# A change to a kernel

A Trainium2 kernel in raw Bass. Each change is traced through the code before it is run; then its result is given, and at the end why.

## The inputs

From the reference program:

~~~python
kernel_name = 'mk_perceiver_d2_seqx_r8_c82c2b'
~~~

The reference program's inputs, by name, type and shape:

~~~text
x: float32 [128, 32, 128]
ctx_768: float32 [128, 257, 96]
L0_xattn_Wq: float32 [128, 1024]
L0_xattn_Wk: float32 [96, 1024]
L0_xattn_Wv: float32 [96, 1024]
L0_xattn_Wo: float32 [1024, 128]
L0_xattn_bo: float32 [128]
L0_attn_Wq: float32 [128, 16, 64]
L0_attn_Wk: float32 [128, 16, 64]
L0_attn_Wv: float32 [128, 16, 64]
L0_attn_Wo: float32 [16, 64, 128]
L0_attn_proj: float32 [64, 64]
L0_attn_W1: float32 [128, 512]
L0_attn_b1: float32 [512]
L0_attn_W2: float32 [512, 128]
L0_attn_b2: float32 [128]
L0_attn_ln1_g: float32 [128]
L0_attn_ln1_b: float32 [128]
L0_attn_ln2_g: float32 [128]
L0_attn_ln2_b: float32 [128]
L0_ffn_gate_w: float32 [8, 128]
L0_ffn_w1: float32 [8, 128, 128]
L0_ffn_b1: float32 [8, 128]
L0_ffn_w2: float32 [8, 128, 128]
L0_ffn_b2: float32 [8, 128]
L0_ffn_w3: float32 [8, 128, 128]
L0_ffn_b3: float32 [8, 128]
L0_ffn_sw1: float32 [256, 128]
L0_ffn_sw2: float32 [256, 128]
L0_ffn_sw3: float32 [128, 256]
L1_xattn_q_w: float32 [128, 128]
L1_xattn_q_b: float32 [128]
L1_xattn_kv_w: float32 [96, 256]
L1_xattn_kv_b: float32 [256]
L1_xattn_proj_w: float32 [128, 128]
L1_xattn_proj_b: float32 [128]
L1_attn_Wq: float32 [128, 128]
L1_attn_Wk: float32 [128, 128]
L1_attn_Wv: float32 [128, 128]
L1_attn_Wo: float32 [128, 128]
L1_attn_bo: float32 [128]
L1_ffn_gate_w: float32 [32, 128]
L1_ffn_expert_gate: float32 [32, 64, 128]
L1_ffn_expert_up: float32 [32, 64, 128]
L1_ffn_expert_down: float32 [32, 128, 64]
L1_ffn_shared_gate_w: float32 [64, 128]
L1_ffn_shared_up_w: float32 [64, 128]
L1_ffn_shared_down_w: float32 [128, 64]
~~~

## The kernel

This version passes the check below. Parts that the changes do not touch are left out, as marked.

~~~python
from contextlib import ExitStack
import numpy as np
import concourse.bass as bass
from concourse import mybir
F32 = mybir.dt.float32
F32R = mybir.dt.float32r
ACT = mybir.ActivationFunctionType
ALU = mybir.AluOpType
AX = mybir.AxisListType
B, N, D = 128, 32, 128
P = 128
T = B * N // P
SEQ = P // N
C, CA = 96, 97
NK = 257
H = 16
# ... lines 17 to 24 left out
E0, E1 = 8, 32
# ... lines 26 to 31 left out
        sb = lambda n, s: ctx.enter_context(nc.sbuf_tensor(n, s, F32))
# ... lines 33 to 41 left out
        self.ps = ctx.enter_context(nc.psum_tensor("ps", [P, 8, 512], F32))
    def sem(self, name):
        self.sems.append(self.nc.alloc_semaphore(name))
        return self.sems[-1]
# ... lines 46 to 78 left out
def stage_xattn(nc, k, w, ctx_q, ctx_k, ctx_l, last_mask, scratch, next_loads, x_dram, ident):
    name = "l0"
    with ExitStack() as ctx:
        sb = lambda n, s: ctx.enter_context(nc.sbuf_tensor(f"{name}_{n}", s, F32))
        sem = lambda n: k.sem(f"{name}_{n}")
        ps = k.ps
# ... lines 85 to 114 left out
        S_B, W_B = 0, 4
        Q_B, Y_B, X_B = S_B, W_B, W_B + 1
# ... lines 117 to 126 left out
        counted, next_in, lp_ok, lp_set, lt_ok = sem("counted"), sem("next_in"), sem("lp_ok"), sem("lp_set"), sem("lt_ok")
# ... lines 128 to 140 left out
        def _(sp):
# ... lines 142 to 180 left out
            for t in range(2, early_tiles):
                load_next(t, t % 2)
                for dst, src in next_loads[few * (t - 2):few * (t - 1)]:
                    sp.dma_start(dst[:], src).then_inc(next_in, 16)
# ... lines 185 to 187 left out
            sp.wait_ge(next_in, 16 * len(next_loads))
        @block.tensor
        def _(pe):
            def turn_x(t):
                pe.wait_ge(xn_ok, t + 1)
                nc.tensor.transpose(ps[:, X_B, 0:P], xn[:, :], k.ident[:, :]).then_inc(xt_mm, 1)
# ... lines 194 to 332 left out
        def _(dve):
            def turned(t):
                dve.wait_ge(xt_mm, t + 1)
                nc.vector.tensor_copy(xnT[:, :], ps[:, X_B, 0:P]).then_inc(xt_sb, 1)
# ... lines 337 to 492 left out
        def _(pool):
            def normal(u, b, j, again):
# ... lines 495 to 497 left out
                nc.gpsimd.tensor_tensor(pn[:, b % 2, :, :], probs[:, b % 2, :, 0:NK - 1],
                                        rden[:, b, :, None].to_broadcast([P, HG, NK - 1]), ALU.mult).then_inc(norm_ok, 1)
                nc.gpsimd.tensor_tensor(last_p[:, j, HG * b:HG * b + HG], probs[:, b % 2, :, NK - 1], rden[:, b, :],
                                        ALU.mult).then_inc(lp_ok, 1)
            def spread_last(t, j):
                pool.wait_ge(lt_ok, t + 1)
                nc.gpsimd.tensor_tensor(last_bd[:, j, :, :], last_pT[:, None, :].to_broadcast([P, SEQ, N]),
                                        last_m[:, :, None].to_broadcast([P, SEQ, N]), ALU.mult).then_inc(last_ok, 1)
# ... lines 506 to 515 left out
def heads_weights(nc, ctx, w, ctx_t, ctx_l, last_mask):
    sizes = {"ka": [CA, D], "va": [CA, D], "wq": [P, D], "wo": [P, D], "hm4": [P, HG], "head_mask": [P, H], "qb": [P, 1]}
    sb = lambda n, size: ctx.enter_context(nc.sbuf_tensor(f"l1_{n}", size, F32))
    bufs = {n: sb(n, size) for n, size in sizes.items()}
# ... lines 520 to 525 stand in the diff
    with ExitStack() as ctx:
        sb = lambda n, s: ctx.enter_context(nc.sbuf_tensor(f"{name}_{n}", s, F32))
        sem = lambda n: k.sem(f"{name}_{n}")
        ps = k.ps
        scale = DH1 ** -0.5
        ka, va, wq, wo, hm4, hm, qb, ctxl, last_m, ctxT = [bufs[n] for n in (
            "ka", "va", "wq", "wo", "hm4", "head_mask", "qb", "ctxl", "last_m", "ctxT")]
# ... lines 533 to 537 left out
        K_W, V_AT = NK - 1, NK
        kv = sb("kv", [P, 2, SEQ, 2 * NK])
# ... lines 540 to 550 left out
        S_B, T_B, KV_B, O_B = 0, 4, 6, 7
# ... lines 552 to 558 left out
        cleared, lp_set, w_out, lw_in, next_in = sem("cleared"), sem("lp_set"), sem("w_out"), sem("lw_in"), sem("next_in")
# ... lines 560 to 570 left out
        def _(sp):
# ... lines 572 to 588 left out
            for dst, src in next_loads:
                sp.dma_start(dst[:], src).then_inc(next_in, 16)
# ... lines 591 to 594 left out
            sp.wait_ge(next_in, 16 * len(next_loads))
# ... lines 596 to 711 left out
        def _(dve):
# ... lines 713 to 765 left out
            nc.vector.tensor_tensor(wohm[:, :, :], wo[:, None, :].to_broadcast([P, H, D]),
                                    hm[:, :, None].to_broadcast([P, H, D]), ALU.mult).then_inc(masked, 1)
# ... lines 768 to 779 left out
        def _(act):
# ... lines 781 to 783 left out
            def turned(t):
                act.wait_ge(xt_mm, t + 1)
                nc.scalar.copy(xnT[:, :], ps[:, T_B, X_AT:X_AT + P]).then_inc(xt_sb, 1)
# ... lines 787 to 796 left out
            def store_kv(v, b, j):
                act.wait_ge(kv_mm, v + 1)
                both = kv[:, j, b, 0:2 * NK].rearrange("p (a c) -> p a c", c=NK)[:, :, 0:K_W]
                nc.scalar.copy(both, ps[:, KV_B, :].rearrange("p (a c) -> p a c", a=2)).then_inc(kv_sb, 1)
            def store_o(v, b, j):
                act.wait_ge(o_mm, v + 1)
                nc.scalar.copy(oT[:, j, :, b, :], ps[:, O_B, 0:P].rearrange("p (h n) -> p h n", h=HG)).then_inc(o_sb, 1)
# ... lines 804 to 820 left out
            nc.scalar.copy(vlast[:, :], ps[:, T_B + 1, 0:B]).then_inc(v_ok, 1)
            act.wait_ge(made, 2)
            nc.scalar.copy(klast[:, :], ps[:, O_B, 0:B]).then_inc(v_ok, 1)
# ... lines 824 to 838 left out
        def _(pool):
            def last_keys(t, j):
                nc.gpsimd.tensor_copy(kv[:, j, :, K_W:NK], klast[:, bass.ds(SEQ * t, SEQ)][:, :, None]).then_inc(kl_ok, 1)
            def spread(t, j):
                pool.wait_ge(q_sb, t + 1)
                shape = [P, SEQ, HG, N]
                nc.gpsimd.tensor_tensor(qbd[:, j, :, :, :],
                                        qT[:, :].rearrange("p (b n) -> p b n", b=SEQ)[:, :, None, :].to_broadcast(shape),
                                        hm4[:, None, :, None].to_broadcast(shape), ALU.mult).then_inc(qbd_ok, 1)
# ... lines 848 to 854 left out
            def spread_last(t):
                pool.wait_ge(lt_ok, t + 1)
                nc.gpsimd.tensor_tensor(last_bd[:, :, :], last_pT[:, None, :].to_broadcast([P, SEQ, N]),
                                        last_m[:, :, None].to_broadcast([P, SEQ, N]), ALU.mult).then_inc(last_ok, 1)
# ... lines 859 to 874 left out
def performer_weights(nc, ctx, w):
# ... lines 876 to 879 left out
    bufs = {n: ctx.enter_context(nc.sbuf_tensor(f"enc_{n}", size, F32)) for n, size in sizes.items()}
    return bufs, [(bufs[n], w[n]) for n in sizes]
def stage_performer(nc, k, bufs, kept):
    dn = float(DH0) ** -0.25
    with ExitStack() as ctx:
        sb = lambda n, s: ctx.enter_context(nc.sbuf_tensor(f"enc_{n}", s, F32))
        ps = k.ps
# ... lines 887 to 890 left out
        with ExitStack() as att:
            sb = lambda n, s: att.enter_context(nc.sbuf_tensor(f"enc_{n}", s, F32))
            sbr = lambda n, s: att.enter_context(nc.sbuf_tensor(f"enc_{n}", s, F32R))
# ... lines 894 to 896 left out
            xs = sbr("xs", [P, T, 2, P])
            shift = sb("shift", [P, T])
            W_Q, W_DQ, W_K, W_DK, W_V = range(5)
            NG = T // 4
# ... lines 901 to 917 left out
            ones, allmax = sb("ones", [1, P]), sb("allmax", [1, 1])
# ... lines 919 to 921 left out
            NH = len(held)
            stored, back = [sem(f"stored{n}") for n in range(NH)], [sem(f"back{n}") for n in range(2)]
# ... lines 924 to 928 left out
            X_B, PAIRS = 6, (0, 4, 2)
# ... lines 930 to 935 left out
            heads = lambda ap: ap.rearrange("p (h d) -> p h d", h=H)
# ... lines 937 to 1088 left out
            def _(act):
# ... lines 1090 to 1139 left out
                def turned(g):
# ... lines 1141 to 1143 left out
                    nc.scalar.copy(xf[:, g % 2, :], ps[:, X_B + g % 2, :]).then_inc(xf_ok, 1)
# ... lines 1145 to 1167 left out
            def _(dve):
                def diagonal(out, sq, ready, done, t):
                    dve.wait_ge(ready, t + 1)
                    nc.vector.tensor_reduce(out[:, :], heads(sq[:, :]), AX.X, ALU.add).then_inc(done, 1)
                def largest_q(t):
                    dve.wait_ge(dq_mm, t + 1)
                    nc.vector.tensor_reduce(mx[:, :], heads(both(BC)), AX.X, ALU.max).then_inc(mx_ok, 1)
# ... lines 1175 to 1177 left out
                def exponent_q(t, j):
                    dve.wait_ge(cc_ok, t + 1)
                    nc.vector.tensor_tensor(heads(eq[:, j, :]), heads(both(BC)),
                                            cc[:, :, None].to_broadcast([P, H, DH0]), ALU.subtract).then_inc(sub_ok, 1)
                def exponent_k(t, j, turns):
                    dve.wait_ge(back[j], 16 * turns)
                    dve.wait_ge(dk_ok, t + 1)
                    nc.vector.tensor_tensor(heads(ek[:, :]), heads(dash[:, j, :]),
                                            dk[:, :, None].to_broadcast([P, H, DH0]), ALU.subtract).then_inc(subk_ok, 1)
                def softened(t):
# ... lines 1188 to 1192 left out
                    nc.vector.tensor_tensor(by_par(pr[:, :, :]), s_all,
                                            by_par(rden[:, :, None]).to_broadcast([P, 2, 8, N]), ALU.mult).then_inc(p_ok, 1)
# ... lines 1195 to 1233 left out
                nc.vector.memset(ones[:, :], 1.0).then_inc(one_ok, 1)
# ... lines 1235 to 1255 left out
            def _(pool):
# ... lines 1257 to 1268 left out
                def halve_weights(n, w, src):
                    nc.gpsimd.tensor_copy(wide[:, 2 * w, :], src[:, :]).then_inc(halves, 1)
# ... lines 1271 to 1278 left out
        with ExitStack() as net:
            sb = lambda n, s: net.enter_context(nc.sbuf_tensor(f"net_{n}", s, F32))
            sem = lambda n: k.sem(f"net_{n}")
            PART = 4
            NG = T // PART
            w1g, cols = sb("w1g", [P, FF]), bufs["cols"]
            up_bias, down_bias, b1p = sb("up_bias", [P, NF]), sb("down_bias", [P, NF]), sb("b1p", [P, NF])
            ones = sb("ones", [P, P])
# ... lines 1287 to 1290 left out
            f4, neg_half, part = sb("f4", [P, 2, PART, D]), sb("neg_half", [P, PART]), sb("part", [P, 5, PART])
# ... lines 1292 to 1296 left out
            T_B, U_B, Y_B = 0, 2, 6
# ... lines 1298 to 1303 left out
            def _(pe):
# ... lines 1305 to 1309 left out
                def up(g, j, c, reused):
                    if reused:
                        pe.wait_ge(h_ok, NF * g + c - NF + 1)
                    nc.tensor.matmul(ps[:, U_B + c, :], w1g[:, c * P:c * P + P], nT[:, j, :], start=True,
                                     stop=True).then_inc(up_mm, 1)
# ... lines 1315 to 1354 left out
            def _(dve):
                nc.vector.memset(ones[:, :], 1.0).then_inc(set_ok, 1)
# ... lines 1357 to 1380 left out
                def variances(g):
# ... lines 1382 to 1388 left out
                    nc.vector.tensor_tensor(part[:, 2, :], col(2), col(5), ALU.add).then_inc(p_ok, 1)
# ... lines 1390 to 1433 left out
            def _(act):
# ... lines 1435 to 1444 left out
                def turned(g, j):
                    act.wait_ge(tr_mm, g + 1)
                    nc.scalar.copy(nT[:, j, :], ps[:, T_B + j, :]).then_inc(tr_ok, 1)
# ... lines 1448 to 1477 left out
            def _(pool):
                wide = [P, PART, D]
                def base(g, j):
                    pool.wait_ge(n_ok, PART * g + PART)
                    r, xs = part_of(res, g), part_of(k.x, g)
# ... lines 1483 to 1486 left out
                    nc.gpsimd.tensor_tensor(r, r, row[:, None, :].to_broadcast(wide), ALU.add).then_inc(base_ok, 1)
                    nc.gpsimd.tensor_tensor(xs, xs, rows[:, 4:5, :].to_broadcast(wide), ALU.add).then_inc(xb_ok, 1)
# ... lines 1489 to 1501 left out
                def added(g, j):
                    pool.wait_ge(fa_ok, g + 1)
                    n, xs = f4[:, j, :, :], part_of(k.x, g)
                    nc.gpsimd.tensor_tensor(n, n, rows[:, 3:4, :].to_broadcast(wide), ALU.mult).then_inc(g_ok, 1)
                    pool.wait_ge(g_ok, g + 1)
                    pool.wait_ge(xb_ok, g + 1)
                    nc.gpsimd.tensor_tensor(xs, n, xs, ALU.add).then_inc(x_ok, 1)
# ... lines 1509 to 1515 left out
def ranked_mask(nc, dve, count, s, gt, eq, lower, mask, n, keep, base):
# ... lines 1517 to 1521 left out
    nc.vector.tensor_tensor(eq, eq, lower[:, None, :, :].to_broadcast(shape), ALU.mult).then_inc(count, 1)
# ... lines 1523 to 1529 left out
def router_logits(nc, k, ctx, name, gate, gate_in, n_experts, logits, sb, sem):
    xn, xnT = sb("xn_r", [P, 2, D]), sb("xnT_r", [P, 2, P])
    xn_ok, xt_mm, xt_sb, lg_mm = sem("xn_ok_r"), sem("xt_mm_r"), sem("xt_sb_r"), sem("lg_mm")
    ps = k.ps
# ... lines 1534 to 1549 left out
    def scalar(act):
        with act.Fori(0, T // 2) as i:
            for j in range(2):
                act.wait_ge(xt_mm, 2 * i + j + 3)
# ... lines 1554 to 1560 stand in the diff
    with ExitStack() as ctx:
        sb = lambda n, s: ctx.enter_context(nc.sbuf_tensor(f"m0_{n}", s, F32))
        sbr = lambda n, s: ctx.enter_context(nc.sbuf_tensor(f"m0_{n}", s, F32R))
        sem = lambda n: k.sem(f"m0_{n}")
        ps = k.ps
        gate, lower = sb("gate", [P, E0]), sb("lower", [P, E0, E0])
        w1, w2, w3 = sb("w1", [P, ED]), sb("w2", [P, ED]), sb("w3", [P, ED])
        bcols = sb("bcols", [P, 3, E0])
        sw12, sw3 = sb("sw12", [P, 4 * P]), sb("sw3", [P, 2, D])
        wide = sbr("wide", [P, 4, ED])
        xn4, xf = sb("xn4", [P, 2, 4, D]), sb("xf", [P, T, P])
# ... lines 1572 to 1594 stand in the diff
        four = lambda b: ps[:, b, :].rearrange("p (t q) -> p t q", t=4)
        shared_no = lambda v: 2 * (v // UNITS) + SHARED.index(v % UNITS)
        is_shared = lambda v: v % UNITS in SHARED
        expert_no = lambda v: E0 * (v // UNITS) + v % UNITS - sum(s < v % UNITS for s in SHARED)
        unit_of = lambda n: [v for v in range(UNITS) if not is_shared(v)][n % E0] + UNITS * (n // E0)
        block = ctx.enter_context(nc.Block())
        @block.sync
        def _(sp):
            sp.dma_start(gate[:, :], w["gate"]).then_inc(g_in, 16)
            sp.dma_start(lower[:, :, :], w["lower"]).then_inc(g_in, 16)
            for dst, src in loads:
# ... lines 1606 to 1624 stand in the diff
            def route(g):
                pe.wait_ge(xf_ok, g + 1)
                for n in range(4):
                    t = 4 * g + n
                    last = nc.tensor.matmul(ps[:, L_B if g else FIRST_B, t * E0:t * E0 + E0], xf[:, t, :], gate[:, :],
                                            start=True, stop=True)
                last.then_inc(lg_mm, 1)
            def turn_gains(g, bank):
# ... lines 1633 to 1638 stand in the diff
                for n in range(4):
                    last = nc.tensor.transpose(ps[0:2 * E0, bank, n * P:n * P + P], comb[:, g % 2, n, :], k.ident[:, :])
                last.then_inc(ct_mm, 1)
            def up(v):
                g, b = v // UNITS, v % 2
                if v > 1:
                    pe.wait_ge(act_ok, v - 1)
                    if is_shared(v - 2):
                        pe.wait_ge(sh_ok, shared_no(v - 2) + 1)
                    else:
                        pe.wait_ge(g3_ok, expert_no(v - 2) + 1)
                if is_shared(v):
                    c = SHARED.index(v % UNITS)
                    pe.wait_ge(xl_ok, g + 1)
                    pe.nop(nofuse=True)
                    for half, done in ((0, g_mm), (1, u_mm)):
                        at_c = (2 * half + c) * P
                        product(nc, ps[:, 2 * half + b, :], [sw_wide[:, m, at_c:at_c + P] for m in range(2)],
                                [xg[:, g % 2, m, :] for m in range(2)]).then_inc(done, 1)
                else:
                    n = expert_no(v)
                    e = n % E0
                    pe.wait_ge(lo_ok, n + 1)
                    pe.nop(nofuse=True)
                    for half, done in ((0, g_mm), (1, u_mm)):
                        product(nc, ps[:, 2 * half + b, :], [wide[:, 2 * half + m, e * P:e * P + P] for m in range(2)],
                                [xs[:, n % 3, m, :] for m in range(2)]).then_inc(done, 1)
            def down(v):
                g = v // UNITS
                if is_shared(v):
                    c = SHARED.index(v % UNITS)
                    pe.wait_ge(sh_ok, shared_no(v) + 1)
                    if c == 0:
                        pe.wait_ge(ct_ok, min(g + 2, NG))
# ... lines 1673 to 1675 left out
                    for n in range(4):
                        last = nc.tensor.matmul(ps[:, ACC + g % 2, n * P:n * P + D], hh[:, v % 3, n * P:n * P + P],
                                                sw3[:, c, :], start=c + n == 0, stop=False)
                    last.then_inc(dn_mm, 1)
                else:
                    n = expert_no(v)
                    e = n % E0
# ... lines 1683 to 1685 left out
                    nc.tensor.matmul(ps[:, X2 + n % 2, :], w2[:, e * D:e * D + D], hh[:, v % 3, :],
                                     start=True, stop=True).then_inc(dn_mm, 1)
            def subtract_consts(g):
# ... lines 1689 to 1695 stand in the diff
                for n in range(4):
                    last = nc.tensor.matmul(ps[:, ACC + g % 2, n * P:n * P + D], acc[:, g % 2, n * P:n * P + P], k.ident[:, :],
                                            start=False, stop=n == 3)
                last.then_inc(at_mm, 1)
            def consts():
                pe.wait_ge(ba_ok, 1)
                for e in range(E0):
                    last = nc.tensor.matmul(ps[:, ACC + 1, e * E0:e * E0 + E0], w2[:, e * D:e * D + D], b1_act[:, :],
                                            start=True, stop=True)
                last.then_inc(c_mm, 1)
            def turn_consts():
                pe.wait_ge(c_ok, 2)
                nc.tensor.transpose(ps[0:E0, ACC + 1, 0:P], const[:, :], k.ident[:, :]).then_inc(constT_mm, 1)
            pe.wait_ge(g_in, 32)
            for g in range(NG):
# ... lines 1711 to 1713 left out
                pe.wait_ge(xa_ok, g + 1)
                for n in range(4):
                    last = nc.tensor.transpose(ps[:, X_B + g % 2, n * P:n * P + P], xn4[:, g % 2, n, :], k.ident[:, :])
# ... lines 1717 to 1723 stand in the diff
            pe.wait_ge(w_in, LOADED)
# ... lines 1725 to 1733 stand in the diff
                    subtract_consts(g - 1)
# ... lines 1735 to 1746 stand in the diff
            turn_back(NG - 1)
        @block.scalar
        def _(act):
# ... lines 1750 to 1757 left out
            def turned(g):
                act.wait_ge(xt_mm, g + 1)
                nc.scalar.copy(xf[:, 4 * g:4 * g + 4, :], four(X_B + g % 2)).then_inc(xf_ok, 1)
            def weights_high():
                act.wait_ge(w_in, LOADED)
                for n, src in enumerate((w1, w3)):
                    nc.scalar.copy(wide[:, 2 * n, :], src[:, :]).then_inc(wh_ok, 1)
                nc.scalar.copy(sw_wide[:, 0, :], sw12[:, :]).then_inc(wh_ok, 1)
            def input_high(g):
                if g > 1:
                    act.wait_ge(u_mm, UNITS * (g - 1))
# ... lines 1769 to 1783 stand in the diff
                    act.wait_ge(dn_mm, v - 2)
                from_up = ps[:, H1 + v % 2, :]
                if is_shared(v):
                    nc.scalar.activation(hh[:, v % 3, :], from_up, ACT.Silu).then_inc(act_ok, 1)
                else:
                    n = expert_no(v)
                    e = n % E0
                    nc.scalar.activation(hh[:, v % 3, :], from_up, ACT.Silu, bias=bcols[:, 0, e:e + 1]).then_inc(act_ok, 1)
                    act.wait_ge(u_mm, v + 1)
                    if n > 3:
                        act.wait_ge(y_ok, n - 3)
                    nc.scalar.activation(g3[:, n % 4, :], ps[:, X3 + v % 2, :], ACT.Identity,
                                         bias=bcols[:, 2, e:e + 1]).then_inc(g3_ok, 1)
# ... lines 1797 to 1799 left out
            for g in range(NG):
                if g < NG - 1:
                    normal(g + 1)
                turned(g)
# ... lines 1804 to 1831 stand in the diff
                if g > 1:
                    dve.wait_ge(xt_mm, g - 1)
                for n in (0, 1):
                    last = normalise(nc, k, xn4[:, g % 2, n, :], 4 * g + n)
                last.then_inc(xv_ok, 1)
            shape = [P, 4, E0, E0]
            def centred(t0, t1, bank, s):
                broad = [P, t1 - t0, E0]
                logits = ps[:, bank, t0 * E0:t1 * E0].rearrange("p (t e) -> p t e", e=E0)
                dve.wait_ge(lg_mm, t1 // 4)
                nc.vector.tensor_reduce(mx[:, t0:t1], logits, AX.X, ALU.max).then_inc(s, 1)
                dve.wait_ge(s, 1)
                nc.vector.tensor_tensor(lg[:, t0:t1, :], logits, mx[:, t0:t1, None].to_broadcast(broad),
                                        ALU.subtract).then_inc(s, 1)
            def scored(t0, t1, s, done):
# ... lines 1847 to 1851 left out
                nc.vector.tensor_tensor(lg[:, t0:t1, :], lg[:, t0:t1, :],
                                        mx[:, t0:t1, None].to_broadcast([P, t1 - t0, E0]), ALU.mult).then_inc(s, 1)
            def rank(g, part):
                base = RANK_OPS * g
                scores = lg[:, 4 * g:4 * g + 4, :]
                if part == 0:
                    if g == 0:
                        dve.wait_ge(st0, 5)
                        dve.wait_ge(g_in, 32)
                    elif g == 1:
                        dve.wait_ge(st, 5)
                    mine, other = scores[:, :, :, None], scores[:, :, None, :]
                    nc.vector.tensor_tensor(gt[:, :, :, :], other.to_broadcast(shape), mine.to_broadcast(shape),
                                            ALU.is_gt).then_inc(rk, 1)
                    nc.vector.tensor_tensor(eq[:, :, :, :], other.to_broadcast(shape), mine.to_broadcast(shape),
                                            ALU.is_equal).then_inc(rk, 1)
                elif part == 1:
                    dve.wait_ge(rk, base + 2)
                    nc.vector.tensor_tensor(eq[:, :, :, :], eq[:, :, :, :], lower[:, None, :, :].to_broadcast(shape),
                                            ALU.mult).then_inc(rk, 1)
                elif part == 2:
                    dve.wait_ge(rk, base + 3)
                    nc.vector.tensor_tensor(gt[:, :, :, :], gt[:, :, :, :], eq[:, :, :, :], ALU.add).then_inc(rk, 1)
                elif part == 3:
                    dve.wait_ge(rk, base + 4)
                    nc.vector.tensor_reduce(mask[:, :, :], gt[:, :, :, :], AX.X, ALU.add).then_inc(rk, 1)
                else:
                    dve.wait_ge(rk, base + 5)
                    if g > 1:
                        dve.wait_ge(ct_mm, g - 1)
                    nc.vector.tensor_scalar(comb[:, g % 2, :, 0:E0], mask[:, :, :], 2.0, 1.0, ALU.is_lt,
                                            ALU.subtract).then_inc(cb_ok, 1)
                    nc.vector.scalar_tensor_tensor(comb[:, g % 2, :, E0:2 * E0], mask[:, :, :], 2.0, scores, ALU.is_lt,
# ... lines 1885 to 1891 stand in the diff
                nc.vector.tensor_tensor(xg[:, g % 2, 1, :], turned_in(g), xg[:, g % 2, 0, :].bitcast(F32),
                                        ALU.subtract).then_inc(xl_ok, 1)
            def shared(v):
# ... lines 1895 to 1898 left out
            def weighed(v):
                n = expert_no(v)
                g, e = n // E0, n % E0
                dve.wait_ge(dn_mm, v + 1)
# ... lines 1903 to 1935 left out
            for g in range(NG - 1):
                normal(g + 1)
                if g == 1:
                    centred(0, 4, FIRST_B, st0)
                if g == 2:
                    scored(0, 4, st0, ex0_ok)
                    rank(0, 0)
                    rank(0, 1)
# ... lines 1944 to 1952 stand in the diff
                if v + 2 < NV and not is_shared(v + 2):
                    low(expert_no(v + 2))
                if is_shared(v):
                    shared(v)
                if v > 1 and not is_shared(v - 2):
# ... lines 1958 to 1963 left out
                    out(g - 1)
                if i == 5 and g:
                    count(g - 1)
# ... lines 1967 to 1979 stand in the diff
        @block.gpsimd
        def _(pool):
# ... lines 1982 to 1991 stand in the diff
                    m = n - g - 1
                    pool.wait_ge(y_ok, n + 1)
                    if m:
                        pool.wait_ge(acc_ok, m)
                    nc.gpsimd.tensor_tensor(acc[:, g % 2, :], acc[:, g % 2, :], yb[:, m % 3, :], ALU.add).then_inc(acc_ok, 1)
            def weights_low(n, src):
# ... lines 1998 to 2015 stand in the diff
    sizes = [(n, [P, D]) for n in ("wq", "wk", "wv", "wo", "bo")] + [("alibi", [P, H, N]), ("hm4", [P, HG])]
    bufs = [ctx.enter_context(nc.sbuf_tensor(f"al_{n}", size, F32)) for n, size in sizes]
    return bufs, [(b, w[n]) for b, (n, size) in zip(bufs, sizes)]
def moe1_weights(nc, ctx, w):
    cols = (E1 + 1) * I1
    sizes = {"wg": [P, cols], "wu": [P, cols], "wd": [P, E1 // 2 + 1, D], "gate": [P, E1], "lower": [P, 8, 8]}
    bufs = {n: ctx.enter_context(nc.sbuf_tensor(f"m1_{n}", size, F32)) for n, size in sizes.items()}
    loads = [(bufs[n], w[n]) for n in sizes]
    bufs["wide"] = ctx.enter_context(nc.sbuf_tensor("m1_wide", [P, 4, cols], F32R))
    return bufs, loads
def stage_alibi(nc, k, bufs, moe, next_loads):
    with ExitStack() as ctx:
        sb = lambda n, s: ctx.enter_context(nc.sbuf_tensor(f"al_{n}", s, F32))
        sem = lambda n: k.sem(f"al_{n}")
        ps = k.ps
# ... lines 2031 to 2033 left out
        next_in, wh_ok = sem("next_in"), sem("wh_ok")
        DA = DH1 + 1
# ... lines 2036 to 2049 left out
        S_B, KQ_B, V_B, O_B, X_B = 0, 4, 5, 6, 7
# ... lines 2051 to 2068 left out
        def part(n):
            return n // 2, slice(HALF * (n % 2), HALF * (n % 2) + HALF)
        @block.sync
        def _(sp):
            for dst, src in next_loads:
                sp.dma_start(dst[:], src).then_inc(next_in, 16)
            sp.wait_ge(next_in, 16 * len(next_loads))
        @block.tensor
        def _(pe):
# ... lines 2078 to 2110 left out
            def step(t, j, has):
# ... lines 2112 to 2118 left out
                if has(3):
                    pe.wait_ge(xn_ok, t + 4)
                    nc.tensor.transpose(ps[:, X_B, 0:P], xn[:, :], k.ident[:, :]).then_inc(xt_mm, 1)
# ... lines 2122 to 2129 left out
                if has(-1):
# ... lines 2131 to 2133 left out
                    nc.tensor.matmul(ps[:, X_B, W_AT:W_AT + D], aT[:, :], wo[:, :], start=True, stop=True).then_inc(wo_mm, 1)
# ... lines 2135 to 2140 left out
        def _(act):
# ... lines 2142 to 2144 left out
            def step(t, j, has):
                if has(3):
                    act.wait_ge(xt_mm, t + 4)
                if has(-1):
                    act.wait_ge(at_mm, t)
                    nc.scalar.copy(aT[:, :], ps[:, X_B, A_AT:A_AT + P]).then_inc(at_ok, 1)
                if has(3):
                    nc.scalar.copy(xnT[:, 1 - j, :], ps[:, X_B, 0:P]).then_inc(xt_sb, 1)
# ... lines 2153 to 2156 left out
                if has(2):
                    act.wait_ge(kq_mm, t + 3)
                    nc.scalar.copy(kq[:, :, :], ps[:, KQ_B, 0:2 * P].rearrange("p (a q) -> p a q", a=2)).then_inc(kq_ok, 1)
# ... lines 2160 to 2164 left out
                if not has(4) and has(0):
                    m, cols = part(t + 4 - T)
                    if t == T - 4:
                        act.wait_ge(next_in, 16 * len(next_loads))
                    nc.scalar.copy(wide[:, 2 * m, cols], raw[m][:, cols]).then_inc(wh_ok, 1)
# ... lines 2170 to 2175 left out
        def _(dve):
# ... lines 2177 to 2189 left out
            def residual(t):
# ... lines 2191 to 2193 left out
                nc.vector.tensor_tensor(xt, ps[:, X_B, W_AT:W_AT + D], xt, ALU.add).then_inc(x_ok, 1)
# ... lines 2195 to 2202 left out
            def divide(t):
                dve.wait_ge(o_mm, t + 1)
                src = ps[:, O_B, 0:H * DA].rearrange("p (h d) -> p h d", h=H)
                nc.vector.reciprocal(rec[:, :, None], src[:, :, DH1:DA]).then_inc(rec_ok, 1)
# ... lines 2207 to 2240 left out
def stage_moe1(nc, k, bufs, out_dram, comb_d):
    NX, NG, NCH, RANK_OPS = E1 + 1, T // 4, E1 // 2 + 1, 14
    NV, TURN_AT, LAG = NG * NCH, 10, 2
    BLOCKS = [(0, 2), (2, 6), (6, 12), (12, NCH)]
    with ExitStack() as ctx:
        sb = lambda n, s: ctx.enter_context(nc.sbuf_tensor(f"m1_{n}", s, F32))
        sbr = lambda n, s: ctx.enter_context(nc.sbuf_tensor(f"m1_{n}", s, F32R))
        sem = lambda n: k.sem(f"m1_{n}")
        ps = k.ps
        wd, wide, gate, lower = [bufs[n] for n in ("wd", "wide", "gate", "lower")]
        xs = sbr("xs", [P, T, 2, P])
# ... lines 2252 to 2258 left out
        comb, ct, cb = sb("comb", [P, T, NX]), sb("ct", [NX, 512]), sb("cb", [P, NCH, 512])
# ... lines 2260 to 2262 left out
        (g_mm, u_mm, sg_ok, hh_ok, h_ok, dn_mm, cb_ok, ct_mm, ct_ok, ct_out, x_ok, stored) = [sem(n) for n in (
            "g_mm u_mm sg_ok hh_ok h_ok dn_mm cb_ok ct_mm ct_ok ct_out x_ok stored").split()]
        back = [sem(f"back{n}") for n in range(len(BLOCKS))]
        GU_B, CT_B, ACC = 0, 4, 6
        X_B, L_B, FIRST_B = 0, 2, 5
        turned_in = lambda g: xf[:, 4 * g:4 * g + 4, :]
# ... lines 2269 to 2275 left out
        def _(sp):
            by_tile = out_dram.rearrange("(t p) d -> p t d", p=P)
            pairs = comb_d[0:E1, :].rearrange("(c two) n -> two c n", two=2)
            def keep(g):
                sp.wait_ge(ct_ok, g + 1)
                sp.dma_start(comb_d[:, 512 * g:512 * g + 512], ct[:, :]).then_inc(ct_out, 16)
                sp.wait_ge(ct_out, 16 * g + 16)
            def spread(g, n):
                a, b = BLOCKS[n]
                whole = min(b, NCH - 1)
                if g:
                    sp.wait_ge(h_ok, NCH * (g - 1) + b)
                for two in range(2):
                    src = pairs[two, a:whole, 512 * g:512 * g + 512]
                    sp.dma_start(cb[I1 * two:I1 * two + I1, a:whole, :],
                                 src[None, :, :].to_broadcast([I1, whole - a, 512])).then_inc(back[n], 16)
                if b > whole:
                    src = comb_d[E1:NX, 512 * g:512 * g + 512]
                    sp.dma_start(cb[0:I1, whole, :], src.to_broadcast([I1, 512])).then_inc(back[n], 16)
# ... lines 2295 to 2306 left out
        def _(pe):
# ... lines 2308 to 2314 left out
            def turn_combined(g):
                pe.wait_ge(cb_ok, g + 1)
                if g:
                    pe.wait_ge(ct_ok, g)
# ... lines 2319 to 2322 left out
            def up(v, g, c):
                rows, b = rows_of(c), GU_B + 2 * (v % 2)
                if c == 0:
                    pe.wait_ge(xl_ok, g + 1)
                if v > 1:
                    pe.wait_ge(hh_ok, v - 1)
                pe.nop(nofuse=True)
                for half, done in ((0, g_mm), (1, u_mm)):
                    product(nc, ps[0:rows, b + half, :], [wide[:, 2 * half + m, c * P:c * P + rows] for m in range(2)],
                            [group(m, g) for m in range(2)]).then_inc(done, 1)
            def down(v, g, c):
# ... lines 2334 to 2341 left out
                last.then_inc(dn_mm, 1)
# ... lines 2343 to 2369 left out
        def _(act):
# ... lines 2371 to 2378 left out
            def turned(g):
                act.wait_ge(xt_mm, g + 1)
                nc.scalar.copy(turned_in(g), four(X_B + g % 2)).then_inc(xf_ok, 1)
# ... lines 2382 to 2385 left out
            def combined_out(g):
                act.wait_ge(ct_mm, g + 1)
                if g:
                    act.wait_ge(ct_out, 16 * g)
                nc.scalar.copy(ct[:, :], ps[0:NX, CT_B, :]).then_inc(ct_ok, 1)
# ... lines 2391 to 2414 left out
        def _(dve):
# ... lines 2416 to 2425 left out
            def rank(g, part):
# ... lines 2427 to 2449 left out
                elif part == 5:
                    dve.wait_ge(rk, base + 7)
                    nc.vector.tensor_tensor(by_eight(ms[:, :, :]), by_eight(of(sc)),
                                            gm[:, :, :, None].to_broadcast([P, 4, 8, 4]), ALU.mult).then_inc(rk, 1)
# ... lines 2454 to 2480 left out
            def up(v, g, c):
                rows = rows_of(c)
                dve.wait_ge(sg_ok, v + 1)
                dve.wait_ge(u_mm, v + 1)
                if v > 2:
                    dve.wait_ge(dn_mm, v - 2)
                nc.vector.tensor_tensor(hh[0:rows, v % 3, :], ps[0:rows, GU_B + 2 * (v % 2) + 1, :], sg[0:rows, v % 2, :],
                                        ALU.mult).then_inc(hh_ok, 1)
            def out(g):
                dve.wait_ge(dn_mm, NCH * g + NCH)
# ... lines 2491 to 2493 left out
            nc.vector.memset(comb[:, :, E1:NX], 1.0).then_inc(ones_ok, 1)
# ... lines 2495 to 2519 left out
        def _(pool):
            def high(g):
                pool.wait_ge(xf_ok, g + 1)
                nc.gpsimd.tensor_copy(group(0, g), turned_in(g)).then_inc(xh_ok, 1)
            def weigh(v, g, c):
                rows, n = rows_of(c), block_of(c)
                pool.wait_ge(hh_ok, v + 1)
                pool.wait_ge(back[n], 16 * (3 if n == len(BLOCKS) - 1 else 2) * (g + 1))
                if v and (c == 0 or c == NCH - 1):
                    pool.wait_ge(h_ok, v)
                h = hh[0:rows, v % 3, :]
                nc.gpsimd.tensor_tensor(h, h, cb[0:rows, c, :], ALU.mult).then_inc(h_ok, 1)
            for g in range(NG):
                high(g)
            for v, g, c in units:
                weigh(v, g, c)
def program(nc, d, out, scratch, kept, combined):
    with ExitStack() as ctx:
        k = Core(nc, ctx)
        with ExitStack() as layer0:
            enc, enc_loads = performer_weights(nc, layer0, {n[2:]: a for n, a in d.items() if n.startswith("e_")})
            stage_xattn(nc, k, {n[3:]: a for n, a in d.items() if n.startswith("a0_")},
                        d["ctx_q"], d["ctx_k"], d["ctx_l"], d["last_mask1"], scratch, enc_loads, d["x"], d["ident"])
            stage_performer(nc, k, enc, kept)
        k.clear_sems()
# ... lines 2545 to 2552 stand in the diff
            stage_alibi(nc, k, al, moe, moe_loads)
            stage_moe1(nc, k, moe, out, combined)
def layout(v):
# ... lines 2556 to 2559 left out
    ca = np.concatenate([c, np.ones((B, NK, 1), f)], axis=2).reshape(T, SEQ, NK, CA)
    ctx_t = ca.transpose(0, 3, 1, 2).reshape(T, CA, SEQ * NK)[:, :C]
    ctx_q = np.tile(ctx_t.reshape(T, NQ, N, SEQ * NK).transpose(0, 2, 1, 3), (1, HG, 1, 1)).reshape(T, P, NQ * SEQ * NK)
    ctx_k = ca[:, :, :256, :C].reshape(T, SEQ, 8, N, C).transpose(0, 3, 1, 2, 4).reshape(T, N, SEQ * 8 * C)
    ctx_k = np.tile(ctx_k, (1, HG, 1))
    ctx_l = ca[:, :, 256].reshape(B, CA).T
# ... lines 2566 to 2570 left out
    d["a0_wkT"] = two(pad(np.asarray(v["L0_xattn_Wk"]).T))
    d["a0_wvT"] = two(pad(np.asarray(v["L0_xattn_Wv"]).T))
    d["a0_wo"] = two(np.asarray(v["L0_xattn_Wo"]))
# ... lines 2574 to 2579 stand in the diff
    d["a1_hm4"] = np.tile(np.repeat(np.eye(HG, dtype=f), DH1, axis=0), (HG, 1))
    d["a1_qb"] = np.asarray(v["L1_xattn_q_b"])[:, None]
    d["a1_bo"] = np.tile(np.asarray(v["L1_xattn_proj_b"])[None, None], (1, T, 1))
    d["last_mask1"] = last_mask.copy()
# ... lines 2584 to 2596 left out
    up = lambda n: np.asarray(v[n]).transpose(2, 0, 1).reshape(D, -1)
# ... lines 2598 to 2620 left out
def kernel(**inputs):
# ... lines 2622 to 2630 left out
    combined = nc.dram_tensor("combined", (E1 + 1, B * N), F32, kind="Internal").ap()
# ... lines 2632 to 2634 left out
~~~

## The check

Each version is built for the chip and then run in the instruction-level simulator with its race detector on. The run must end, and the outputs must be finite and agree with the reference within bounds. A version can fail by a data race, a semaphore race, a deadlock, NaN or inf, wrong values, a read of memory that it has not written, or a refusal by the build. The simulator fills memory that was never written with NaN and refuses most reads of bytes that still belong to an earlier tile.

## Change 1, to the kernel above

~~~diff
--- before.py
+++ after.py
@@ -520,6 +520,7 @@
     bufs["ctxl"], bufs["last_m"], bufs["ctxT"] = sb("ctxl", [CA, B]), sb("last_m", [P, SEQ]), sb("ctxT", [CA, 3, SEQ * NK])
     loads = [(bufs[n], w[n]) for n in sizes] + [(bufs["ctxl"], ctx_l), (bufs["last_m"], last_mask)]
     loads += [(bufs["ctxT"][0:C, j, :], ctx_t[t]) for t, j in ((0, 2), (1, 1))]
+    loads += [(bufs["ctxT"][C:CA, :, :], w["ones"])]
     return bufs, loads
 def stage_heads(nc, k, w, bufs, ctx_t, scratch, next_loads):
     name = "l1"
@@ -1554,7 +1555,7 @@
                 act.wait_ge(lg_mm, 2 * i + j + 1)
                 nc.scalar.copy(xnT[:, j, :], ps[:, j, 0:P]).then_inc(xt_sb, 1)
     return tensor, vector, scalar, lg_mm
-def stage_moe0(nc, k, w, next_loads, next_ones, gains_d):
+def stage_moe0(nc, k, w, next_loads, gains_d):
     ED, NG, UNITS = E0 * D, T // 4, 10
     NV, RANK_OPS = NG * UNITS, 5
     SHARED = (4, 9)
@@ -1572,23 +1573,23 @@
         shift, mx = sb("shift", [P, T]), sb("mx", [P, T])
         lg = sb("lg", [P, T, E0])
         gt, eq, mask = sb("gt", [P, 4, E0, E0]), sb("eq", [P, 4, E0, E0]), sb("mask", [P, 4, E0])
-        comb, ct, cb = sb("comb", [P, 2, 4, 2 * E0]), sb("ct", [2 * E0, 2, 512]), sb("cb", [P, 2, E0, 512])
+        comb, ct, cb = sb("comb", [P, 2, 4, 2 * E0]), sb("ct", [2 * E0, 3, 512]), sb("cb", [P, 2, E0, 512])
         b1_act, const, const_T = sb("b1_act", [P, E0]), sb("const", [P, E0]), sb("const_T", [E0, D])
         sw_wide, xg = sbr("sw_wide", [P, 2, 4 * P]), sbr("xg", [P, 2, 2, 512])
         xh_ok, xl_ok = sem("xh_ok"), sem("xl_ok")
-        xw, xs = sb("xw", [P, 3, 512]), sbr("xs", [P, 3, 2, 512])
+        xw, xs = sb("xw", [P, 4, 512]), sbr("xs", [P, 3, 2, 512])
         hh, g3 = sb("hh", [P, 3, 512]), sb("g3", [P, 4, 512])
         yb, acc = sb("yb", [P, 3, 512]), sb("acc", [P, 2, 512])
         (g_in, w_in, ln, sh_set, xv_ok, xa_ok, xt_mm, xf_ok, lg_mm, st0, ex0_ok, st, ex_ok, rk) = [
             sem(n) for n in "g_in w_in ln sh_set xv_ok xa_ok xt_mm xf_ok lg_mm st0 ex0_ok st ex_ok rk".split()]
         wh_ok, wl_ok, ba_ok, c_mm, c_ok, ct_ready = [sem(n) for n in "wh_ok wl_ok ba_ok c_mm c_ok ct_ready".split()]
-        constT_mm, next_in, row_ok = sem("constT_mm"), sem("next_in"), sem("row_ok")
+        constT_mm, next_in = sem("constT_mm"), sem("next_in")
         cb_ok, ct_mm, ct_ok, ct_out = sem("cb_ok"), sem("ct_mm"), sem("ct_ok"), sem("ct_out")
-        back = [sem("back0"), sem("back1")]
+        back = [[sem(f"back{j}{n}") for n in range(4)] for j in range(2)]
         (xw_ok, hi_ok, lo_ok, g_mm, u_mm, act_ok, g3_ok, sh_ok, dn_mm, y_ok, acc_ok, at_mm, x_ok) = [sem(n) for n in (
             "xw_ok hi_ok lo_ok g_mm u_mm act_ok g3_ok sh_ok dn_mm y_ok acc_ok at_mm x_ok").split()]
         H1, X3, X2, ACC = 0, 2, 4, 6
-        X_B, L_B, FIRST_B = 0, 2, 3
+        X_B, L_B, FIRST_B = 0, X2 + 1, X2
         loads = [(w1, w["w1"]), (w3, w["w3"]), (bcols, w["bcols"]), (sw12, w["sw12"]), (w2, w["w2"]), (sw3, w["sw3"])]
         LOADED = 16 * len(loads)
         turned_in = lambda g: xf[:, 4 * g:4 * g + 4, :].rearrange("p t q -> p (t q)")
@@ -1606,19 +1607,19 @@
                 sp.dma_start(dst[:], src).then_inc(w_in, 16)
             def spread(g):
                 sp.wait_ge(ct_ok, g + 1)
-                sp.dma_start(gains_d[0:E0, 512 * g:512 * g + 512], ct[E0:2 * E0, g % 2, :]).then_inc(ct_out, 16)
+                sp.dma_start(gains_d[0:E0, 512 * g:512 * g + 512], ct[E0:2 * E0, g % 3, :]).then_inc(ct_out, 16)
                 sp.wait_ge(ct_out, 16 * g + 16)
                 if g > 1:
                     sp.wait_ge(xw_ok, E0 * (g - 1))
-                for n in range(2):
-                    src = gains_d[4 * n:4 * n + 4, 512 * g:512 * g + 512]
-                    sp.dma_start(cb[:, g % 2, 4 * n:4 * n + 4, :],
-                                 src[None, :, :].to_broadcast([P, 4, 512])).then_inc(back[n], 16)
-            spread(0)
-            for dst, src in next_loads:
-                sp.dma_start(dst[:], src).then_inc(next_in, 16)
-            for g in range(1, NG):
+                for n in range(4):
+                    src = gains_d[2 * n:2 * n + 2, 512 * g:512 * g + 512]
+                    sp.dma_start(cb[:, g % 2, 2 * n:2 * n + 2, :],
+                                 src[None, :, :].to_broadcast([P, 2, 512])).then_inc(back[g % 2][n], 16)
+            for g in range(NG):
                 spread(g)
+                if g == 1:
+                    for dst, src in next_loads:
+                        sp.dma_start(dst[:], src).then_inc(next_in, 16)
             sp.wait_ge(next_in, 16 * len(next_loads))
         @block.tensor
         def _(pe):
@@ -1633,6 +1634,8 @@
                 pe.wait_ge(cb_ok, 2 * g + 2)
                 if g:
                     pe.wait_ge(ct_ok, g)
+                if g == 2:
+                    pe.wait_ge(ct_ready, 1)
                 if g > 2:
                     pe.wait_ge(x_ok, g - 2)
                 pe.nop(nofuse=True)
@@ -1689,7 +1692,7 @@
                 if g == 0:
                     pe.wait_ge(ct_ready, 1)
                 for n in range(4):
-                    nc.tensor.matmul(ps[:, ACC + g % 2, n * P:n * P + D], ct[0:E0, g % 2, n * P:n * P + P], const_T[:, :],
+                    nc.tensor.matmul(ps[:, ACC + g % 2, n * P:n * P + D], ct[0:E0, g % 3, n * P:n * P + P], const_T[:, :],
                                      start=False, stop=False)
             def turn_back(g):
                 pe.wait_ge(acc_ok, (E0 - 1) * (g + 1))
@@ -1717,7 +1720,7 @@
                 last.then_inc(xt_mm, 1)
                 if g:
                     route(g - 1)
-                if g == 5:
+                if g == 3:
                     turn_gains(0, ACC)
             route(NG - 1)
             pe.wait_ge(xf_ok, NG)
@@ -1725,9 +1728,10 @@
             pe.wait_ge(wl_ok, 3)
             for v in range(NV):
                 g, i = v // UNITS, v % UNITS
-                if v < 2:
+                up(v)
+                if v == 2:
+                    pe.wait_ge(st0, 2)
                     pe.wait_ge(st, 2)
-                up(v)
                 if v > 1:
                     down(v - 2)
                 if i == 1 and g:
@@ -1735,12 +1739,14 @@
                 if i == 3 and g:
                     turn_back(g - 1)
                 if g == 0:
-                    if i == 2:
+                    if i == 3:
                         consts()
-                    if i == 4:
+                    if i == 5:
                         turn_consts()
-                if i == (2 if g else 3) and g < NG - 1:
-                    turn_gains(g + 1, ACC + g % 2)
+                if g == 0 and i == 2:
+                    turn_gains(1, ACC)
+                if i == 9 and g < NG - 2:
+                    turn_gains(g + 2, ACC + (g + 1) % 2)
             down(NV - 2)
             down(NV - 1)
             subtract_consts(NG - 1)
@@ -1769,15 +1775,15 @@
                 nc.scalar.copy(xg[:, g % 2, 0, :], turned_in(g)).then_inc(xh_ok, 1)
             def gains_out(g):
                 act.wait_ge(ct_mm, g + 1)
-                if g > 1:
-                    act.wait_ge(ct_out, 16 * g - 16)
-                    act.wait_ge(dn_mm, UNITS * (g - 1) + 1)
-                nc.scalar.copy(ct[:, g % 2, :], ps[0:2 * E0, ACC + max(g - 1, 0) % 2, :]).then_inc(ct_ok, 1)
+                if g > 2:
+                    act.wait_ge(ct_out, 16 * g - 32)
+                    act.wait_ge(dn_mm, UNITS * (g - 2) + 3)
+                nc.scalar.copy(ct[:, g % 3, :], ps[0:2 * E0, ACC + max(g - 1, 0) % 2, :]).then_inc(ct_ok, 1)
             def high(n):
                 act.wait_ge(xw_ok, n + 1)
                 if n > 2:
                     act.wait_ge(u_mm, unit_of(n - 3) + 1)
-                nc.scalar.copy(xs[:, n % 3, 0, :], xw[:, n % 3, :]).then_inc(hi_ok, 1)
+                nc.scalar.copy(xs[:, n % 3, 0, :], xw[:, n % 4, :]).then_inc(hi_ok, 1)
             def activated(v):
                 act.wait_ge(g_mm, v + 1)
                 if v > 2:
@@ -1804,28 +1810,30 @@
                 if g == 1:
                     act.wait_ge(st0, 2)
                     nc.scalar.activation(lg[:, 0:4, :], lg[:, 0:4, :], ACT.Exp).then_inc(ex0_ok, 1)
-                if g == 3:
+                if g == 2:
                     weights_high()
-                if g == 5:
+                if g == 4:
                     gains_out(0)
+            high(0)
+            high(1)
             act.wait_ge(st, 2)
             nc.scalar.activation(lg[:, 4:T, :], lg[:, 4:T, :], ACT.Exp).then_inc(ex_ok, 1)
+            input_high(0)
             nc.scalar.activation(b1_act[:, :], bcols[:, 0, :], ACT.Silu).then_inc(ba_ok, 1)
-            high(0)
-            high(1)
-            input_high(0)
             for v in range(NV):
                 g, i = v // UNITS, v % UNITS
-                if i == 7 and g < NG - 1:
-                    input_high(g + 1)
+                activated(v)
                 if v + 2 < NV and not is_shared(v + 2):
                     high(expert_no(v + 2))
-                activated(v)
-                if i == (3 if g else 4) and g < NG - 1:
-                    gains_out(g + 1)
                 if v == 6:
                     act.wait_ge(constT_mm, 1)
                     nc.scalar.copy(const_T[:, :], ps[0:E0, ACC + 1, 0:P]).then_inc(ct_ready, 1)
+                if v == 2:
+                    gains_out(1)
+                if i == 9 and g < NG - 2:
+                    gains_out(g + 2)
+                if i == 7 and g < NG - 1:
+                    input_high(g + 1)
         @block.vector
         def _(dve):
             def normal(g):
@@ -1885,7 +1893,7 @@
                                                    ALU.mult).then_inc(cb_ok, 1)
             def low(n):
                 dve.wait_ge(hi_ok, n + 1)
-                nc.vector.tensor_tensor(xs[:, n % 3, 1, :], xw[:, n % 3, :], xs[:, n % 3, 0, :].bitcast(F32),
+                nc.vector.tensor_tensor(xs[:, n % 3, 1, :], xw[:, n % 4, :], xs[:, n % 3, 0, :].bitcast(F32),
                                         ALU.subtract).then_inc(lo_ok, 1)
             def input_low(g):
                 dve.wait_ge(xh_ok, g + 1)
@@ -1944,9 +1952,9 @@
                 if g == 3:
                     for part in (2, 3, 4):
                         rank(0, part)
-            centred(4, T, L_B, st)
             low(0)
             low(1)
+            centred(4, T, L_B, st)
             scored(4, T, st, ex_ok)
             for v in range(NV):
                 g, i = v // UNITS, v % UNITS
@@ -1967,13 +1975,14 @@
                 if g == 0:
                     if i == 0:
                         rank(1, 0)
+                        rank(1, 1)
                     if i == 1:
-                        for part in (1, 2, 3, 4):
+                        for part in (2, 3, 4):
                             rank(1, part)
-                    if i == 3:
+                    if i == 4:
                         consts()
-                if i > 4 and g < NG - 2:
-                    rank(g + 2, i - 5)
+                if 2 < i < 8 and g < NG - 2:
+                    rank(g + 2, i - 3)
             weighed(NV - 2)
             out(NG - 1)
             count(NG - 1)
@@ -1982,10 +1991,10 @@
             def weigh(n):
                 g, e = n // E0, n % E0
                 pool.wait_ge(xf_ok, g + 1)
-                pool.wait_ge(back[e // 4], 16 * g + 16)
-                if n > 2:
-                    pool.wait_ge(lo_ok, n - 2)
-                nc.gpsimd.tensor_tensor(xw[:, n % 3, :], turned_in(g), cb[:, g % 2, e, :], ALU.mult).then_inc(xw_ok, 1)
+                pool.wait_ge(back[g % 2][e // 2], 16 * (g // 2) + 16)
+                if n > 3:
+                    pool.wait_ge(lo_ok, n - 3)
+                nc.gpsimd.tensor_tensor(xw[:, n % 4, :], turned_in(g), cb[:, g % 2, e, :], ALU.mult).then_inc(xw_ok, 1)
             def summed(n):
                 g, e = n // E0, n % E0
                 if e:
@@ -1998,18 +2007,16 @@
                 pool.wait_ge(wh_ok, n + 1)
                 nc.gpsimd.tensor_tensor(wide[:, 2 * n + 1, :], src[:, :], wide[:, 2 * n, :].bitcast(F32),
                                         ALU.subtract).then_inc(wl_ok, 1)
-            nc.gpsimd.memset(next_ones, 1.0).then_inc(row_ok, 1)
-            pool.wait_ge(row_ok, 1)
             for n, src in enumerate((w1, w3)):
                 weights_low(n, src)
             pool.wait_ge(wh_ok, 3)
             nc.gpsimd.tensor_tensor(sw_wide[:, 1, :], sw12[:, :], sw_wide[:, 0, :].bitcast(F32),
                                     ALU.subtract).then_inc(wl_ok, 1)
-            for n in range(3):
+            for n in range(4):
                 weigh(n)
             for v in range(NV + 3):
-                if v + 3 < NV and not is_shared(v + 3) and expert_no(v + 3) > 2:
-                    weigh(expert_no(v + 3))
+                if v + 4 < NV and not is_shared(v + 4) and expert_no(v + 4) > 3:
+                    weigh(expert_no(v + 4))
                 if v > 2 and not is_shared(v - 3):
                     summed(expert_no(v - 3))
 def alibi_weights(nc, ctx, w):
@@ -2545,8 +2552,7 @@
         with ExitStack() as layer1:
             heads, heads_loads = heads_weights(nc, layer1, {n[3:]: a for n, a in d.items() if n.startswith("a1_")},
                                                d["ctx_t"], d["ctx_l"], d["last_mask1"])
-            stage_moe0(nc, k, {n[2:]: a for n, a in d.items() if n.startswith("m_")}, heads_loads, heads["ctxT"][C:CA, :, :],
-                       combined)
+            stage_moe0(nc, k, {n[2:]: a for n, a in d.items() if n.startswith("m_")}, heads_loads, combined)
             al, al_loads = alibi_weights(nc, layer1, {n[2:]: a for n, a in d.items() if n.startswith("s_")})
             stage_heads(nc, k, {n[3:]: a for n, a in d.items() if n.startswith("a1_")}, heads, d["ctx_t"], scratch, al_loads)
             moe, moe_loads = moe1_weights(nc, layer1, {n[2:]: a for n, a in d.items() if n.startswith("g_")})
@@ -2574,6 +2580,7 @@
     d["a0_bo"] = np.tile(np.asarray(v["L0_xattn_bo"])[None, None], (1, T, 1))
     kv = np.concatenate([np.asarray(v["L1_xattn_kv_w"]), np.asarray(v["L1_xattn_kv_b"])[None]], axis=0)
     d["a1_ka"], d["a1_va"] = kv[:, :D], kv[:, D:]
+    d["a1_ones"] = np.ones((1, 3, SEQ * NK), f)
     d["a1_wq"] = np.asarray(v["L1_xattn_q_w"])
     d["a1_wo"] = np.asarray(v["L1_xattn_proj_w"])
     d["a1_head_mask"] = np.repeat(np.eye(H, dtype=f), DH1, axis=0)
~~~

### Trace

Step 1, hunks in order.
- `heads_weights`: one more load, ctxT row C:CA from `w["ones"]`.
- `stage_moe0` signature: `next_ones` goes.
- Buffers and semaphores: ct has 3 slots, xw has 4, row_ok goes, back becomes 2x4 semaphores, L_B=5, FIRST_B=4.
- SP: ct slot g%3, four broadcasts per group, next_loads after spread(1).
- PE: turn_gains gains a ct_ready wait at g==2; ct slot g%3; turn_gains(0) at g==3; the `st` wait moves from v<2 to v==2; consts i=3, turn_consts i=5; turn_gains(1) at v=2, turn_gains(g+2) at i=9.
- ACT: gains_out waits, high reads xw n%4, the orders of prologue and loop change.
- DVE: low reads xw n%4, low(0) and low(1) come before centred(4,T), rank and consts move.
- Pool: new back waits, xw depth 4, memset removed.
- program and layout: new argument list, `a1_ones`.

Step 2, constants. T=32, NG=8, NV=80, shared units at i=4 and 9. PSUM: H1 0-1, X3 2-3, X2 4-5, ACC 6-7, X_B 0-1.

Step 3. Can down or up overwrite logits not yet read? route(0) writes bank 4, routes 1..7 write bank 5. up(0) writes banks 0 and 2, up(1) banks 1 and 3; neither holds logits now, and banks 0-1 are free after `pe.wait_ge(xf_ok, NG)`. down(0) writes bank 4 at v=2, down(1) bank 5 at v=3. Just before down(0) stand `pe.wait_ge(st0, 2)` and `pe.wait_ge(st, 2)`, and centred's second increment follows its last PSUM read. While DVE reads bank 5, PE can only be in banks 0-3. Closed by those two waits.

Step 4. Does the new prologue order deadlock? ACT high(0) waits xw_ok 1, thus pool weigh(0), thus back[0][0]>=16, thus spread(0), thus ct_ok 1, thus gains_out(0) at ACT g=4, thus ct_mm 1 from PE g=3, thus cb_ok 2 from rank(0,4) at DVE g=3. DVE normal(4) there waits xt_mm 3, which PE has given before g=3's transposes. scored needs ex0_ok from ACT g=1, which needs st0 2 from DVE g=1, which needs lg_mm 1 from PE g=1. Pool's weights_low needs wh_ok from ACT g=2, on loads that SP issues first. Then low(0) and low(1) need hi_ok 2, which ACT gives before its `st` wait; DVE then raises st, ACT raises ex_ok, scored runs. The chain is acyclic.

Step 5. First trips of the unit loop. up(0) needs lo_ok 1. ACT v=0: activated(0), then high(2). DVE v=0: low(2), rank(1,0), rank(1,1); part 1 has its own wait rk base+2. ACT v=1: high(3) needs xw_ok 4 (pool starts with four) and u_mm 1. DVE v=1: low(3), then rank parts 2..4, so cb_ok=4. PE v=2: up(2), down(0), turn_gains(1) on cb_ok 4 and ct_ok 1. ACT v=2: gains_out(1) on ct_mm 2. No wait points forward.

Step 6. Does activated before high close a loop in the steady state? DVE v's low(unit v+2) needs ACT v's activated(v), which needs up(v), which needs lo_ok of unit v from DVE v-2, act_ok v-1, and g3_ok or sh_ok of unit v-2. activated(v) also needs dn_mm v-2, from down(v-3) at PE v-1. high's u_mm wait names unit v-1 or v-2. All are earlier. The line that places input_low is left out; input_high(g+1) at i=7 depends only on up(7) and earlier DVE trips.

Step 7. Banks 6 and 7. turn_gains(0) bank 6, gains_out(0) reads ACC+0; turn_gains(1) bank 6 after ct_ok 1, gains_out(1) reads ACC+0. consts writes bank 7 at v=3, DVE reads it at v=4, turn_consts waits c_ok 2 at v=5, ACT reads at v=6 and raises ct_ready. turn_gains(2) at v=9 uses ACC+1=7. Could it overwrite the const transpose? `pe.wait_ge(ct_ready, 1)` at g==2 stops that. gains_out(2) reads ACC+1. Middle: turn_gains(3) at v=19 uses bank 6 after x_ok 1, so after out(0); group 1 accumulates in bank 7. Last: turn_gains(7) at v=59, bank 6, x_ok 5 covers group 4. Each shared group opens with `ct_ok, min(g + 2, NG)`: group 0 waits for 2, group 1 for 3, so the gains have left that bank first.

Step 8. ct with three slots. gains_out(3) rewrites slot 0: ct_out>=16 covers the store of group 0. Its other reader is subtract_consts(0) at PE v=11, after down(9) (dn_mm=10) and before down(10). ACT waits dn_mm>=13. The Trainium skill's TensorE page states that matmuls complete in program order, so 13 implies the subtract has read. That wait is met at PE v=14, before v=19. gains_out(7) takes slot 1, last read for group 4 at v=51; its wait is 53, given at v=54. subtract_consts(7) finds slot 1 intact.

Step 9. comb slots: rank(k,4) waits ct_mm k-1, meaning transpose k-2 is done. rank(2) runs at v=3..7 and PE wants cb_ok 6 at v=9. rank(7) is at g=5, within g<6. Ranks never overlap on DVE: rank(1) ends at v=1, rank(2) starts at v=3.

Step 10. xw depth. weigh(n) waits lo_ok n-3, so low(n-4) is done, and high(n-4) before it; weigh(4) rewrites slot 0 after lo_ok 1. Readers use n%4 in both high and low. Pool v=1 gives unit 5, expert 4; experts 0..3 come first, none is skipped. xs stays at three slots under the u_mm wait.

Step 11. back. Group 0 waits 16 on back[0][n], group 1 waits 16 on back[1][n], group 2 waits 32, group 7 waits 64. Can a partial count of two DMAs in flight satisfy one? The DMA page warns of this for a shared semaphore. spread(g+2) first waits xw_ok E0*(g+1), which means every weigh of group g has passed its full count, so no two are in flight on one semaphore. That same wait frees cb slot g%2. Broadcasts cover rows 2n..2n+1, matching e//2.

Step 12. SP order. spread(1) needs ct_ok 2 from ACT v=2, and next_loads feed nothing inside this stage. spread(2) needs ct_ok 3 from ACT v=9; pool wants it at v=16. `sp.wait_ge(next_in, 16 * len(next_loads))` counts the added entry.

Step 13. The ones row. Who writes ctxT[96] now? The DMA, from `d["a1_ones"]` of shape (1,3,1028), into [1,3,1028]; the key becomes "ones" after `n[3:]`. The other loads write rows 0..95, disjoint. The SP wait before the block ends covers it. How kernel() declares d's arrays is left out. row_ok has no other printed user, and the lost wait guarded only the memset.

Step 14. Space. ct and xw each grow by 2 KiB per partition. Printed moe0 tensors add to 153408 bytes, the heads buffers to 14996, together 168404; with x (16384) about 185 KB of 208 KiB, other Core tensors left out. Semaphores rise by 5 net; the total is left out.

Step 15. Weighing. No fault follows from the printed lines. The riskiest new access is turn_gains(2) into bank 7 over the constants' transpose, closed by `pe.wait_ge(ct_ready, 1)`; next is down(0) over the logits in bank 4, closed by the st0 and st waits. The remaining doubt lies in unseen lines and in space or semaphore totals. The forecast is a pass.

Verdict before the run: it passes the check (chance of passing: 87 in 100).

### Result

The version passed the check. It also gave the right result on a Trainium2 chip.

## Why change 1 passed

A near version failed with a semaphore race:

~~~text
SemaphoreRace: SP (I-7074) increments semaphore 130:m0_back2 from 16 to 32 and is not ordered after Pool (I-9872)'s wait for it >= 16, which can be met by SP (I-7067) (incremented it to 16) and also by this update: on hardware the wait may pass after either.
~~~

From that version to this one:

~~~diff
--- before.py
+++ after.py
@@ -1586,5 +1586,5 @@
         constT_mm, next_in = sem("constT_mm"), sem("next_in")
         cb_ok, ct_mm, ct_ok, ct_out = sem("cb_ok"), sem("ct_mm"), sem("ct_ok"), sem("ct_out")
-        back = [sem(f"back{n}") for n in range(4)]
+        back = [[sem(f"back{j}{n}") for n in range(4)] for j in range(2)]
         (xw_ok, hi_ok, lo_ok, g_mm, u_mm, act_ok, g3_ok, sh_ok, dn_mm, y_ok, acc_ok, at_mm, x_ok) = [sem(n) for n in (
             "xw_ok hi_ok lo_ok g_mm u_mm act_ok g3_ok sh_ok dn_mm y_ok acc_ok at_mm x_ok").split()]
@@ -1615,5 +1615,5 @@
                     src = gains_d[2 * n:2 * n + 2, 512 * g:512 * g + 512]
                     sp.dma_start(cb[:, g % 2, 2 * n:2 * n + 2, :],
-                                 src[None, :, :].to_broadcast([P, 2, 512])).then_inc(back[n], 16)
+                                 src[None, :, :].to_broadcast([P, 2, 512])).then_inc(back[g % 2][n], 16)
             for g in range(NG):
                 spread(g)
@@ -1992,5 +1992,5 @@
                 g, e = n // E0, n % E0
                 pool.wait_ge(xf_ok, g + 1)
-                pool.wait_ge(back[e // 2], 16 * g + 16)
+                pool.wait_ge(back[g % 2][e // 2], 16 * (g // 2) + 16)
                 if n > 3:
                     pool.wait_ge(lo_ok, n - 3)
~~~

The easiest place to break is the gains broadcast. `spread(1)` has no `xw_ok` wait, since that stands under `if g > 1`; only `ct_ok` 2 holds it. `gains_out(1)` now runs at ACT `v == 2`, where the last `high` issued is `high(3)`, so only `weigh(0)` to `weigh(3)` are known to be past their waits. `weigh(4)`, the first to wait for `e // 2 == 2`, may still be waiting.

In the near version group 1's broadcast raised the same `back[2]` from 16 to 32, so Pool's wait for 16 could be met by either update. The message names `m0_back2`, 16 to 32. In the printed Pool code only `weigh(4)` and `weigh(5)` wait for 16 on `back[2]`; the message gives only an id, so it does not say which of the two.

The passing line is `.then_inc(back[g % 2][n], 16)` with `16 * (g // 2) + 16`. Group 1 raises another semaphore, and the next raise of `back[0][n]` is in `spread(2)`, after `sp.wait_ge(xw_ok, E0 * (g - 1))`, that is 8: all waits of group 0 have passed.

The kernel before the change shared semaphores too, but `gains_out(1)` stood at `i` 4, after `high(5)`, which needs `xw_ok` 6 and so orders `weigh(4)`'s wait, the first on `back[1]`; `weigh(6)` and `weigh(7)` wait later for a count that Pool has already seen reached. The message states the rule; the DMA page gives the hardware ground, that completions of two DMAs in flight can jointly fill a count.

The trace in hindsight. The forecast was right. Step 11 decided it: it put groups 0 and 1 on separate semaphores, gave the waits as 16, 16, 32 and 64, and used `xw_ok` to show that no two broadcasts are in flight on one semaphore. It did not say that moving `gains_out(1)` to `v == 2` is by itself enough to make the split, or some further order ahead of group 1's increment, necessary. Recounting confirms step 8 (13 and 53), step 14 (153408 and 14996 bytes, net 5 semaphores) and step 10. The pass settles the open doubts of steps 13 and 14: how `kernel()` declares `a1_ones`, and the space and semaphore totals with the unprinted tensors. Step 6 left the place of `input_low` open, on a left-out line; the run ended without deadlock.

To carry over. When a producer is moved earlier in a pipelined loop, check for each semaphore shared by successive groups that the next group's increment is still ordered after the first wait on it by the group before, or after the increments that this wait counted, also for the semaphores that only the later items wait on; a separate data slot does not give that order.
